# A change to a kernel

A Trainium2 kernel in raw Bass. Each change is traced through the code before it is run; then its result is given, and at the end why.

## The inputs

From the reference program:

~~~python
kernel_name = 'mk_sandwich_d1_jaxref_r8_2dea79'
~~~

The reference program's inputs, by name, type and shape:

~~~text
L0_attn_x: float32 [8, 256, 128]
L0_attn_Wk: float32 [128, 128]
L0_attn_bk: float32 [128]
L0_attn_Wq: float32 [128, 128]
L0_attn_bq: float32 [128]
L0_attn_Wv: float32 [128, 128]
L0_attn_bv: float32 [128]
L0_attn_Wlr: float32 [128, 1]
L0_attn_blr: float32 [1]
L0_attn_W1: float32 [128, 128]
L0_attn_b1: float32 [128]
L0_attn_W2: float32 [128, 128]
L0_attn_b2: float32 [128]
L0_ffn_ln_g: float32 [128]
L0_ffn_ln_b: float32 [128]
L0_ffn_rW: float32 [128, 8]
L0_ffn_rb: float32 [8]
L0_ffn_W1: float32 [8, 128, 256]
L0_ffn_b1: float32 [8, 256]
L0_ffn_W2: float32 [8, 256, 128]
L0_ffn_b2: float32 [8, 128]
~~~

## The kernel

This version passes the check below. Parts that the changes do not touch are left out, as marked.

~~~python
from contextlib import ExitStack
import concourse.bass as bass
from concourse import mybir
ALU = mybir.AluOpType
ACT = mybir.ActivationFunctionType
AX_X = mybir.AxisListType.X
F32 = mybir.dt.float32
F32R = mybir.dt.float32r
P = 128
BLOCK = 512
LN_EPS = 1e-5
LR = 0.01
WD = 0.01
MAX_ALR = 0.1
ADAM_EPS = 1e-8
def widths(D, E, HF):
    packs = []
    for names in ((("Wk", D), ("Wv", D), ("W1", D), ("Wlr", D), ("blr", 1), ("vectors", 7 + E * HF // D)),
                  (("W2", D), ("W2T", D), ("Wq", D), ("rW", E), ("rb", E), ("b2", D))):
        pack, first = {}, 0
# ... lines 21 to 25 left out
def memory_and_experts(nc, x, early, late, fW1, fW2, out):
    B, S, D = x.shape
    E, H, HF = fW1.shape
    N = B * S
    T = N // P
    NB = N // BLOCK
    TB = BLOCK // P
    C = HF // P
    assert D == P and H == P and T == NB * TB
    UB = E * C
    STEPS = NB * E
# ... lines 37 to 40 left out
    with ExitStack() as ctx:
        def sb(name, shape, dt=F32):
            return ctx.enter_context(nc.sbuf_tensor(name, shape, dt))
        def sem(name):
            return ctx.enter_context(nc.semaphore(name))
        bank = [ctx.enter_context(nc.psum_tensor(f"bank{i}", [P, BLOCK], F32)) for i in range(8)]
        x_tok = sb("x_tok", [P, T, D])
        xn_tok = sb("xn_tok", [P, T, D])
        x1_tok = xn_tok
        xnT = sb("xnT", [P, N])
        kT = sb("kT", [P, N])
        vT = sb("vT", [P, N])
        sig1 = sb("sig1", [P, N])
        s1 = sb("s1", [P, N])
        h1T = sb("h1T", [P, N])
        sig2 = sb("sig2", [P, N])
        s2 = sb("s2", [P, N])
        alrT = sb("alrT", [P, N])
        qT = sb("qT", [P, N])
# ... lines 60 to 62 left out
        dz1_tok = h1T[:].rearrange("p (t d) -> p t d", d=D)
        hvT, eT, dh1T = vT, vT, vT
        dpT = alrT
        dz2T, dz1T = sig2, sig1
# ... lines 67 to 73 stand in the diff
        z_lo = sb("z_lo", [P, N], F32R)
        fW_raw = sb("fW_raw", [P, E * HF])
        fW1_hi = sb("fW1_hi", [P, E * HF], F32R)
        fW1_lo = sb("fW1_lo", [P, E * HF], F32R)
        fW2_sb = sb("fW2_sb", [P, E * C * H])
        TE = TB * E
        w_parts = sb("w_parts", [P, NB, 4 * TE], F32R)
        wT = sb("wT", [P, NB * P], F32R)
        b2_raw = sb("b2_raw", [P, BLOCK])
        b2_diag = sb("b2_diag", [P, BLOCK], F32R)
# ... lines 84 to 86 left out
        G_RING = len(g_buf)
        y_tok = xnT[:].rearrange("p (t d) -> p t d", d=D)
        ident = sb("ident", [P, P])
# ... lines 90 to 92 left out
        def part(pack, at, name):
            first, width = at[name]
            return pack[:, first:first + width]
        wk_sb, wv_sb, w1_sb, wlr_b, blr_b, cols = (part(early_sb, early_at, n) for n in early_at)
# ... lines 97 to 103 stand in the diff
        bn = sb("bn", [P, 2])
        stats = sb("stats", [P, T, 6])
        LX, LR_, L1, LZ, LY = range(5)
        mv = sb("mv", [P, 5, T, 2])
        vpe = sb("vpe", [P, 5, T])
        rstd = sb("rstd", [P, 5, T])
        neg_shift = sb("neg_shift", [P, T])
        minus_half = sb("minus_half", [P, TB])
        TOP_K, SORTED = 2, 8
        NO_MATCH = -3.0e38
# ... lines 114 to 121 left out
        x_in = [sem(f"x_in{i}") for i in range(NB)]
        early_in, late_in, fw1_in, fw2_in = (sem(n) for n in ("early_in", "late_in", "fw1_in", "fw2_in"))
        out_done = sem("out_done")
        zeroed, ident_ready, half_ready, table_ready, rest_ready = (sem(n) for n in (
            "zeroed", "ident_ready", "half_ready", "table_ready", "rest_ready"))
        b2_zeroed, b2_in, b2_high, b2_ready, fw_hi_done, fw_lo_done = (sem(n) for n in (
            "b2_zeroed", "b2_in", "b2_high", "b2_ready", "fw_hi_done", "fw_lo_done"))
        dve_step = sem("dve_step")
        vpe_ready = [sem(f"vpe_ready{i}") for i in range(5)]
        rstd_ready = [sem(f"rstd_ready{i}") for i in range(5)]
        xn_ready, k_mm, kT_ready, v_mm, z1_mm, sig1_ready, nsig1_ready = (sem(n) for n in (
            "xn_ready", "k_mm", "kT_ready", "v_mm", "z1_mm", "sig1_ready", "nsig1_ready"))
        s1_done, h1_done, hv_done, alr_mm, alr_ready, z2_mm, sig2_ready, nsig2_ready, s2_done = (sem(n) for n in (
            "s1_done", "h1_done", "hv_done", "alr_mm", "alr_ready", "z2_mm", "sig2_ready", "nsig2_ready", "s2_done"))
        e_done, m2_done, dz2_done, dh1_mm, dh1_done, m1_done, dz1_done = (
            sem(n) for n in ("e_done", "m2_done", "dz2_done", "dh1_mm", "dh1_done", "m1_done", "dz1_done"))
# ... lines 138 to 152 stand in the diff
        LAG = {"dh1": -1, "dz2": -1, "z2": 0, "h1": 0, "n2": 0, "z1": 1, "alr": 0, "gw2": -1, "dz1": -1,
               "v": 1, "gw1": -1, "k": 0, "n1": 1, "kp": 2, "x": 3, "fw": 1}
        def wave(w):
            if w == NB:
                last = NB - 1
                yield from (("dh1", last), ("dz2", last), ("q", 0), ("gw2", last), ("dz1", last), ("q", 1),
                            ("gw1", last), ("q", 2), ("q", 3))
                return
            for what in WAVE:
                b = w + LAG[what]
                if 0 <= b < NB:
                    yield what, b
        TURNS = [("x", 0), ("x", 1), ("x", 2)]
        for w in range(NB + 1):
            TURNS += [step for step in wave(w) if step[0] in ("x", "k", "h1", "dz2", "dz1")]
        PARTS = [(TB * b, TB) for b in range(NB - 1)] + [(T - TB, TB // 2), (T - TB // 2, TB // 2)]
        def part_tiles(q):
            return slice(PARTS[q][0], sum(PARTS[q]))
# ... lines 171 to 187 stand in the diff
            return tensor[:, b * BLOCK:(b + 1) * BLOCK]
        def tok(tensor, b):
            return tensor[:, TB * b:TB * b + TB, :]
        def col(i):
            return cols[:, i:i + 1]
# ... lines 193 to 196 left out
        def _(sp):
            def load_x(b):
                sp.dma_start(tok(x_tok, b), tok(x_v, b)).then_inc(x_in[b], 16)
# ... lines 200 to 215 left out
            for q in range(len(PARTS)):
                sp.wait_ge(yn_done, q + 1)
                sp.dma_start(out_v[:, part_tiles(q), :], x1_tok[:, part_tiles(q), :]).then_inc(out_done, 16)
            sp.wait_ge(out_done, 16 * len(PARTS))
        @block.gpsimd
        def _(pool):
            pool.memset(ident[:], 0.0).then_inc(zeroed, 1)
# ... lines 223 to 225 left out
            pool.memset(minus_half[:], -0.5).then_inc(half_ready, 1)
            pool.wait_ge(half_ready, 1)
            def rsqrt(ln, b, where=None):
                where = where or slice(TB * b, TB * b + TB)
                pool.wait_ge(vpe_ready[ln], b + 1)
                pool.tensor_tensor(rstd[:, ln, where], vpe[:, ln, where],
                                   minus_half[:, 0:where.stop - where.start],
                                   ALU.pow).then_inc(rstd_ready[ln], 1)
            rsqrt(LX, 0)
            rsqrt(LX, 1)
            rsqrt(LX, 2)
            rsqrt(LX, 3)
# ... lines 238 to 262 stand in the diff
            for q in (NB - 1, NB):
                rsqrt(LY, q, part_tiles(q))
        @block.tensor
        def _(pe):
            def mm(out_, lhsT, rhs, start=True, stop=True):
                return pe.matmul(out_, lhsT, rhs, start=start, stop=stop)
            def transposed(kind, b, pieces):
# ... lines 270 to 272 left out
                for i in range(TB):
                    last = pe.transpose(bank[7][:, i * P:(i + 1) * P], pieces(i), ident[:])
                last.then_inc(tr_mm, 1)
            def feature_major_x(b):
                pe.wait_ge(xn_ready, b + 1)
                transposed("x", b, lambda i: xn_tok[:, TB * b + i, :])
            def token_major(kind, source, b, ready):
                pe.wait_ge(ready, b + 1)
                transposed(kind, b, lambda i: source[:, b * BLOCK + i * P:b * BLOCK + (i + 1) * P])
            def k_product(b):
                pe.wait_ge(tr_out, turn("x", b) + 1)
                if b:
                    pe.wait_ge(kT_ready, b)
                if b >= 2:
                    pe.wait_ge(alr_ready, b - 1)
# ... lines 288 to 298 stand in the diff
                mm(bank[2][:], wv_sb, cut(xnT, b)).then_inc(v_mm, 1)
            def alr_product(b):
                pe.wait_ge(kT_ready, min(b + 2, NB))
                if b:
                    pe.wait_ge(alr_ready, b)
                mm(bank[1][:], wlr_b, cut(xnT, b)).then_inc(alr_mm, 1)
            def z1_product(b):
# ... lines 306 to 309 left out
                mm(bank[3][:], w1_sb, cut(kT, b)).then_inc(z1_mm, 1)
            def z2_product(b):
# ... lines 312 to 317 left out
                mm(bank[5][:], w2_sb, cut(h1T, b)).then_inc(z2_mm, 1)
            def dh1_product(b):
                pe.wait_ge(dz2_done, b + 1)
                if b:
                    pe.wait_ge(dh1_done, b)
                mm(bank[6][:], w2T_sb, cut(dz2T, b)).then_inc(dh1_mm, 1)
            def gradient(into, left, right, b, kind, done):
                pe.wait_ge(tr_out, turn(kind, b) + 1)
                for t in tiles(b):
                    last = mm(into, left[:, t, :], right[:, t, :], start=(t == 0), stop=(t == T - 1))
                if b == NB - 1:
                    last.then_inc(done, 1)
            def keep_clock(scratch, count):
                for _ in range(count):
                    pe.transpose(bank[scratch][:, 0:P], ident[:], ident[:])
# ... lines 333 to 349 left out
                "gw2": lambda b: gradient(bank[0][:, 0:P], h1_tok, dz2_tok, b, "dz2", gw2_mm),
                "gw1": lambda b: gradient(bank[4][:, 0:P], k_tok, dz1_tok, b, "dz1", gw1_mm),
            }
            for w in range(NB + 1):
# ... lines 354 to 427 stand in the diff
                return mm(into, w_hi, a_lo, start=False, stop=stop)
            def hidden(n):
# ... lines 430 to 441 stand in the diff
                pe.wait_ge(g_done, C * m + C)
                if m >= len(Y_BANK):
                    pe.wait_ge(acc_done, m - len(Y_BANK) + 1)
                for i in range(TB):
                    if m == STEPS - 1:
                        into = bank[LAST_BANK[i // HALF]]
                        if i == HALF:
                            last.then_inc(y_mm, 1)
                    for c in range(C):
                        last = mm(into[:, i * P:(i + 1) * P], g_buf[(C * m + c) % G_RING][:, i * P:(i + 1) * P],
# ... lines 452 to 467 stand in the diff
                    b2_term(due(B2_TERM, slot))
# ... lines 469 to 477 stand in the diff
                    w_transpose(due(W_TR, slot))
        @block.scalar
        def _(act):
            def copy(dst, src, s, **kw):
                act.activation(dst, src, ACT.Identity, **kw).then_inc(s, 1)
            def sigmoid(b, product, source, into, bias, s):
                act.wait_ge(product, b + 1)
                act.activation(cut(into, b), source[:], ACT.Sigmoid, bias=bias).then_inc(s, 1)
            def one_less(b, sig, into, ready, read, s):
# ... lines 487 to 490 left out
                act.activation(into[:, slot * BLOCK:(slot + 1) * BLOCK], cut(sig, b), ACT.Identity,
                               scale=-1.0, bias=1.0).then_inc(s, 1)
            def transposed(kind, b, into):
                n = turn(kind, b)
                act.wait_ge(tr_mm, n + 1)
                act.activation(into, bank3(7), ACT.Identity).then_inc(tr_out, 1)
# ... lines 497 to 505 left out
            def sig2_out(b):
                sigmoid(b, z2_mm, bank[5], sig2, col(B2), sig2_ready)
            def nsig2_out(b):
                one_less(b, sig2, nsig2, sig2_ready, dz2_done, nsig2_ready)
            def fw1_high(piece):
                if piece == 0:
                    act.wait_ge(fw1_in, 16)
                s = slice(piece * E * HF // PIECES, (piece + 1) * E * HF // PIECES)
# ... lines 514 to 520 stand in the diff
            act.activation(gb_tmp[:, 0:1], minus_half[:, 0:1], ACT.Sigmoid).then_inc(table_ready, 1)
            xnT_out(0)
            act.wait_ge(early_in, 16)
            kT_out(0)
# ... lines 525 to 535 left out
                "dz2": lambda b: transposed("dz2", b, tok(dz2_tok, b)),
                "dz1": lambda b: transposed("dz1", b, tok(dz1_tok, b)),
            }
            for w in range(NB + 1):
# ... lines 540 to 572 stand in the diff
                    act.wait_ge(y_mm, (n - G_RING) // C + 1)
                act.activation(g_buf[n % G_RING], bank[H_BANK[n % len(H_BANK)]][:], ACT.Gelu,
# ... lines 575 to 581 stand in the diff
            for slot in range(-AHEAD, STEPS):
# ... lines 583 to 594 stand in the diff
                    wT_out(due(W_TR, slot))
        @block.vector
        def _(dve):
# ... lines 598 to 606 left out
            def run(*pieces):
                pieces = list(pieces)
                while pieces:
                    pieces = [p for p in pieces if next(p, "end") != "end"]
            def span(b):
                return slice(TB * b, TB * b + TB)
            def statistics(ln, where, source):
                for i, t in enumerate(where):
                    last = dve.bn_stats(stats[:, t, :], source(i, t))
                yield from link(last)
                for t in where:
                    last = dve.bn_aggr(mv[:, ln, t, :], stats[:, t, :])
                yield from link(last)
# ... lines 620 to 627 stand in the diff
            def x_stats(b):
                dve.wait_ge(x_in[b], 16)
                run(statistics(LX, tiles(b), lambda i, t: x_tok[:, t, :]))
# ... lines 631 to 637 stand in the diff
                                         in1=cut(sig1, b), op0=ALU.add, op1=ALU.mult).then_inc(s1_done, 1)
                dve.wait_ge(s1_done, b + 1)
                dve.tensor_tensor(cut(h1T, b), cut(s1, b), cut(kT, b), ALU.add).then_inc(h1_done, 1)
            def ring(tensor, b):
                slot = b % NSIG_RING
                return tensor[:, slot * BLOCK:(slot + 1) * BLOCK]
            def layer1_slope(b):
                dve.wait_ge(nsig1_ready, b + 1)
                dve.scalar_tensor_tensor(out=ring(nsig1, b), in0=cut(s1, b), scalar=1.0, in1=ring(nsig1, b),
                                         op0=ALU.subtract, op1=ALU.mult).then_inc(m1_done, 1)
            def target(b):
                dve.wait_ge(v_mm, b + 1)
                dve.wait_ge(h1_done, b + 1)
                dve.scalar_tensor_tensor(out=cut(hvT, b), in0=bank[2][:], scalar=col(BV), in1=cut(h1T, b),
                                         op0=ALU.add, op1=ALU.subtract).then_inc(hv_done, 1)
            def layer2(b):
                dve.wait_ge(sig2_ready, b + 1)
                dve.scalar_tensor_tensor(out=cut(s2, b), in0=bank[5][:], scalar=col(B2),
                                         in1=cut(sig2, b), op0=ALU.add, op1=ALU.mult).then_inc(s2_done, 1)
                dve.wait_ge(s2_done, b + 1)
                dve.wait_ge(hv_done, b + 1)
                dve.tensor_tensor(cut(eT, b), cut(hvT, b), cut(s2, b), ALU.subtract).then_inc(e_done, 1)
                dve.wait_ge(nsig2_ready, b + 1)
                dve.scalar_tensor_tensor(out=ring(nsig2, b), in0=cut(s2, b), scalar=1.0, in1=ring(nsig2, b),
                                         op0=ALU.subtract, op1=ALU.mult).then_inc(m2_done, 1)
                dve.wait_ge(e_done, b + 1)
                dve.wait_ge(alr_ready, b + 1)
                dve.scalar_tensor_tensor(out=cut(dpT, b), in0=cut(eT, b), scalar=-GRAD_SCALE,
                                         in1=cut(alrT, b), op0=ALU.mult, op1=ALU.mult).then_inc(dp_done, 1)
                dve.wait_ge(dp_done, b + 1)
                dve.wait_ge(m2_done, b + 1)
                dve.scalar_tensor_tensor(out=cut(dz2T, b), in0=ring(nsig2, b), scalar=1.0, in1=cut(dpT, b),
                                         op0=ALU.add, op1=ALU.mult,
                                         accum_out=gb[:, 1, b:b + 1]).then_inc(dz2_done, 1)
# ... lines 672 to 676 left out
            def layer1_back(b):
# ... lines 678 to 681 left out
                dve.scalar_tensor_tensor(out=cut(dz1T, b), in0=ring(nsig1, b), scalar=1.0, in1=cut(dh1T, b),
                                         op0=ALU.add, op1=ALU.mult,
                                         accum_out=gb[:, 0, b:b + 1]).then_inc(dz1_done, 1)
            def adam(new, old, g, tmp, rcp, ready):
                yield from link(dve.tensor_scalar(tmp, g, -1.0, ADAM_EPS, ALU.mult, ALU.add))
                yield from link(dve.scalar_tensor_tensor(out=tmp, in0=g, scalar=ADAM_EPS, in1=tmp, op0=ALU.add,
                                              op1=ALU.max))
                yield from link(dve.reciprocal(rcp, tmp))
                yield from link(dve.scalar_tensor_tensor(out=tmp, in0=g, scalar=-LR, in1=rcp, op0=ALU.mult, op1=ALU.mult))
                last = dve.scalar_tensor_tensor(out=new, in0=old, scalar=1.0 - LR * WD, in1=tmp,
                                                op0=ALU.mult, op1=ALU.add)
                last.then_inc(ready, 1)
# ... lines 694 to 714 left out
                    layer2(w)
            fw1_low(NB - 1)
            dve.wait_ge(late_in, 16)
# ... lines 718 to 768 stand in the diff
                    dve.wait_ge(rest_ready, 2)
                dve.wait_ge(lg_mm, b + 1)
                dve.tensor_tensor(lg[:, span(b), 0:E], bank[4][:, 0:TB * E].rearrange("p (t e) -> p t e", e=E),
                                  rb_b.unsqueeze(1).to_broadcast([P, TB, E]), ALU.add).then_inc(lg_read, 1)
                yield
                dve.wait_ge(lg_read, b + 1)
                for t in tiles(b):
                    last = dve.max(ranked[:, t, :], lg[:, t, 0:E])
# ... lines 777 to 781 left out
                dve.scalar_tensor_tensor(out=tok(gate, b),
                                         in0=pair_sum[:, span(b)].unsqueeze(2).to_broadcast([P, TB, E]),
                                         scalar=-0.5, in1=lg[:, span(b), 0:E], op0=ALU.mult,
                                         op1=ALU.add).then_inc(gate_in, 1)
                dve.wait_ge(dve_step, copied)
                for t in tiles(b):
                    last = dve.match_replace(marked[:, t, :], chosen[:, t, :], lg[:, t, :], -NO_MATCH)
                yield from link(last)
                yield from link(dve.tensor_tensor(tok(picked, b), marked[:, span(b), 0:E], lg[:, span(b), 0:E],
                                                  ALU.is_gt))
                yield from link(dve.tensor_scalar(tok(picked, b), tok(picked, b), 0.5, None, ALU.mult))
            def route(b):
                dve.wait_ge(gate_ready, b + 1)
                dve.scalar_tensor_tensor(out=tok(w_tok, b), in0=tok(gate, b), scalar=1.0, in1=tok(picked, b),
                                         op0=ALU.add, op1=ALU.mult).then_inc(w_ready, 1)
# ... lines 797 to 811 stand in the diff
                                                    in1=bank[B2_BANK][:, i * P:(i + 1) * P],
                                                    op0=ALU.mult, op1=ALU.add)
                last.then_inc(init_done, 1)
            def add_expert(m):
# ... lines 816 to 822 left out
                for i, t in enumerate(tiles(j)):
                    last = dve.scalar_tensor_tensor(out=y_tok[:, t, :],
# ... lines 825 to 827 left out
                last.then_inc(acc_done, 1)
            def add_last_expert(half):
                dve.wait_ge(y_mm, STEPS + half)
                dve.wait_ge(acc_done, STEPS - 1)
                for i in range(half * HALF, half * HALF + HALF):
                    t = T - TB + i
                    last = dve.scalar_tensor_tensor(out=y_tok[:, t, :],
# ... lines 835 to 837 left out
                last.then_inc(acc_done, 1)
            def y_stats(q):
                first, count = PARTS[q]
                dve.wait_ge(acc_done, (first // TB + 1) * E + (1 if q == NB else 0))
                yield from statistics(LY, range(first, first + count), lambda i, t: y_tok[:, t, :])
                plus_eps(LY, part_tiles(q))
            def y_norm(q):
                where = part_tiles(q)
                dve.wait_ge(rstd_ready[LY], q + 1)
                dve.wait_ge(centred, where.start // TB + 1)
                for t in range(where.start, where.stop):
                    last = dve.tensor_scalar(y_tok[:, t, :], y_tok[:, t, :], mv[:, LY, t, 0:1],
                                             rstd[:, LY, t:t + 1], ALU.subtract, ALU.mult)
# ... lines 851 to 886 stand in the diff
                    run(choose(due(CHOOSE, slot)))
                if due(ROUTE, slot):
                    run(route(due(ROUTE, slot)))
            add_last_expert(0)
            run(y_stats(NB - 1))
# ... lines 892 to 896 left out
def kernel(**inputs):
# ... lines 898 to 902 left out
    E, D, HF = a["ffn_W1"].shape
    vectors = [a[f"attn_{n}"] for n in ("bk", "bq", "bv", "b1", "b2")] + [a["ffn_ln_g"], a["ffn_ln_b"]]
    parts = {
# ... lines 906 to 928 left out
~~~

## The check

Each version is built for the chip and then run in the instruction-level simulator with its race detector on. The run must end, and the outputs must be finite and agree with the reference within bounds. A version can fail by a data race, a semaphore race, a deadlock, NaN or inf, wrong values, a read of memory that it has not written, or a refusal by the build. The simulator fills memory that was never written with NaN and refuses most reads of bytes that still belong to an earlier tile.

## Change 1, to the kernel above

~~~diff
--- before.py
+++ after.py
@@ -67,7 +67,7 @@
         NSIG_RING = 2
         nsig1 = sb("nsig1", [P, NSIG_RING * BLOCK])
         nsig2 = sb("nsig2", [P, NSIG_RING * BLOCK])
-        r_sig1, r_h1T, r_sig2, rT = s1, xnT, s2, vT
+        r_s1, r_h1T, r_s2, rT = s1, xnT, s2, vT
         zT = alrT
         zt_tok = h1_tok
         z_hi = sb("z_hi", [P, N], F32R)
@@ -97,7 +97,8 @@
         w2_sb, w2T_sb, wq_sb, rw_sb, rb_b, _ = (part(late_sb, late_at, n) for n in late_at)
         BK, BQ, BV, B1, B2, G, BB, FB1 = range(8)
         w1n, w2n = sb("w1n", [P, P]), sb("w2n", [P, P])
-        adam_tmp = sb("adam_tmp", [P, 2, P])
+        adam_tmp = sb("adam_tmp", [P, 4, P])
+        warm = sb("warm", [P, 1])
         gb = sb("gb", [P, 2, NB])
         gbs = sb("gbs", [P, 2])
         gb_tmp = sb("gb_tmp", [P, 2])
@@ -138,15 +139,15 @@
         tr_mm, tr_out, q_mm, qT_ready, gw2_mm, gw1_mm, w2n_ready, w1n_ready, bn_ready = (
             sem(n) for n in ("tr_mm", "tr_out", "q_mm", "qT_ready", "gw2_mm", "gw1_mm",
                              "w2n_ready", "w1n_ready", "bn_ready"))
-        rz1_mm, rsig1_ready, rh1_done, rz2_mm, rsig2_ready, r_done, r_tr = (sem(n) for n in (
-            "rz1_mm", "rsig1_ready", "rh1_done", "rz2_mm", "rsig2_ready", "r_done", "r_tr"))
+        rz1_mm, rs1_ready, rh1_done, rz2_mm, rs2_ready, r_done, r_tr = (sem(n) for n in (
+            "rz1_mm", "rs1_ready", "rh1_done", "rz2_mm", "rs2_ready", "r_done", "r_tr"))
         x1_ready, zt_ready, zt_tr, zT_ready, zhi_done, zlo_done = (
             sem(n) for n in ("x1_ready", "zt_ready", "zt_tr",
                              "zT_ready", "zhi_done", "zlo_done"))
         lg_mm, gate_in, gate_ready, w_ready, w_high, w_low, w_tr, wT_ready = (sem(n) for n in (
             "lg_mm", "gate_in", "gate_ready", "w_ready", "w_high", "w_low", "w_tr", "wT_ready"))
-        rs1_done, rs2_done, shift_ready, centred, lg_read, dp_done = (sem(n) for n in (
-            "rs1_done", "rs2_done", "shift_ready", "centred", "lg_read", "dp_done"))
+        shift_ready, centred, lg_read, dp_done = (sem(n) for n in (
+            "shift_ready", "centred", "lg_read", "dp_done"))
         h_mm, g_done, y_mm, b2_mm, init_done, acc_done, yn_done = (sem(n) for n in (
             "h_mm", "g_done", "y_mm", "b2_mm", "init_done", "acc_done", "yn_done"))
         WAVE = ["dh1", "dz2", "z2", "h1", "n2", "z1", "alr", "gw2", "dz1", "v", "gw1", "k", "n1", "kp", "x", "fw"]
@@ -171,17 +172,29 @@
         def turn(kind, b):
             return TURNS.index((kind, b))
         WARM_UP = 28
+        Q_BANK = (1, 2)
         H_BANK, Y_BANK, B2_BANK = (0, 1, 5), (6, 2), 3
         LAST_BANK = (4, 7)
         HALF = TB // 2
         AHEAD = 2
+        H_SUM, R_SUM = -5, -4
         NORM_R, RESIDUAL, NORM_Z, Y_STATS, Y_NORM, Z_LOW, CHOOSE, ROUTE = -2, -1, 0, 1, 2, 2, 4, 5
         R_TR, Z_TR, LOGITS, GATE, W_TR, B2_TERM = -2, 2, 3, 5, 7, 8
         CENTRE = 4
         def due(position, slot):
             b, rest = divmod(slot - position, E)
             return b + 1 if rest == 0 and 0 <= b < NB - 1 else None
-        RZ1, RZ2 = (0, 1, 2, 0), (3, 5, 6, 2)
+        RETRIEVED = [(0, HALF), (HALF, HALF)] + [(TB * b, TB) for b in range(1, NB)]
+        RZ1, RZ2 = (3, 5, 7, 5, 6), (6, 2, 3, 2, 6)
+        R_BANK, Z_BANK = (4, 0, 4, 4, 4), (7, 1, 7, 7, 7)
+        def piece_tiles(p):
+            return range(RETRIEVED[p][0], sum(RETRIEVED[p]))
+        def piece_span(p):
+            return slice(RETRIEVED[p][0], sum(RETRIEVED[p]))
+        def piece(tensor, p):
+            return tensor[:, RETRIEVED[p][0] * P:sum(RETRIEVED[p]) * P]
+        def piece_width(p):
+            return RETRIEVED[p][1] * P
         def tiles(b):
             return range(TB * b, TB * b + TB)
         def cut(tensor, b):
@@ -238,25 +251,29 @@
             pool.memset(lg[:], NO_MATCH).then_inc(rest_ready, 1)
             pool.memset(chosen[:], NO_MATCH).then_inc(rest_ready, 1)
             pool.memset(b2_raw[:], 0.0).then_inc(b2_zeroed, 1)
-            rsqrt(LR_, 0)
-            rsqrt(LZ, 0)
-            rsqrt(L1, 0)
             pool.wait_ge(b2_in, 16 * P // E)
+            pool.wait_ge(w1n_ready, 1)
             pool.tensor_scalar(b2_diag[:], b2_raw[:], 1.0, 0.0, ALU.mult, ALU.add).then_inc(b2_high, 1)
             pool.wait_ge(b2_high, 1)
-            for i, first in enumerate((TE, 3 * TE)):
-                rows = slice(first, first + TE)
-                pool.tensor_tensor(b2_diag[rows, :], b2_raw[rows, :], b2_diag[rows, :].bitcast(F32),
-                                   ALU.subtract).then_inc(b2_ready, 1)
-                pool.wait_ge(b2_ready, i + 1)
+            pool.tensor_tensor(b2_diag[2 * TE:, :], b2_raw[2 * TE:, :], b2_diag[2 * TE:, :].bitcast(F32),
+                               ALU.subtract).then_inc(b2_ready, 1)
+            pool.wait_ge(b2_ready, 1)
+            def piece_rsqrt(ln, p):
+                rsqrt(ln, p, piece_span(p))
+            piece_rsqrt(LR_, 0)
+            piece_rsqrt(LR_, 1)
+            piece_rsqrt(LZ, 0)
+            piece_rsqrt(L1, 0)
+            piece_rsqrt(LZ, 1)
+            piece_rsqrt(L1, 1)
             for slot in range(-AHEAD, STEPS):
                 b = due(NORM_R, slot)
                 if b:
-                    rsqrt(LR_, b)
+                    piece_rsqrt(LR_, b + 1)
                 b = due(RESIDUAL, slot)
                 if b:
-                    rsqrt(LZ, b)
-                    rsqrt(L1, b)
+                    piece_rsqrt(LZ, b + 1)
+                    piece_rsqrt(L1, b + 1)
                 b = due(Y_STATS, slot - E)
                 if b:
                     rsqrt(LY, b - 1)
@@ -288,11 +305,13 @@
                 mm(bank[1][:], wk_sb, cut(xnT, b)).then_inc(k_mm, 1)
             def q_product(b):
                 pe.wait_ge(late_in, 16)
-                if b:
-                    pe.wait_ge(qT_ready, b)
-                else:
+                if b == 0:
                     pe.wait_ge(alr_ready, NB)
-                mm(bank[1][:], wq_sb, cut(xnT, b)).then_inc(q_mm, 1)
+                if b == 1:
+                    pe.wait_ge(hv_done, NB)
+                if b >= len(Q_BANK):
+                    pe.wait_ge(qT_ready, b - len(Q_BANK) + 1)
+                mm(bank[Q_BANK[b % len(Q_BANK)]][:], wq_sb, cut(xnT, b)).then_inc(q_mm, 1)
             def v_product(b):
                 if b:
                     pe.wait_ge(hv_done, b)
@@ -354,74 +373,83 @@
                 for what, b in wave(w):
                     if what in steps:
                         steps[what](b)
-            def rz1_product(b):
-                if b == 0:
+            def rz1_product(p):
+                if p == 0:
                     pe.wait_ge(w1n_ready, 1)
-                pe.wait_ge(qT_ready, 1 if b == 0 else NB)
-                if b == 2:
-                    pe.wait_ge(hv_done, NB)
-                if b == NB - 1:
-                    pe.wait_ge(rs1_done, 1)
-                mm(bank[RZ1[b]][:], w1n[:], cut(qT, b)).then_inc(rz1_mm, 1)
-            def rz2_product(b):
-                pe.wait_ge(rh1_done, b + 1)
-                if b == 0:
+                pe.wait_ge(qT_ready, NB)
+                if p == 3:
+                    pe.wait_ge(rs1_ready, 2)
+                if p == 4:
+                    pe.wait_ge(rs2_ready, 1)
+                mm(bank[RZ1[p]][:, 0:piece_width(p)], w1n[:], piece(qT, p)).then_inc(rz1_mm, 1)
+            def rz2_product(p):
+                if p == 0:
                     pe.wait_ge(w2n_ready, 1)
                     pe.wait_ge(dh1_done, NB)
-                if b == NB - 1:
-                    pe.wait_ge(rs1_done, 3)
-                mm(bank[RZ2[b]][:], w2n[:], cut(r_h1T, b)).then_inc(rz2_mm, 1)
-            def r_transpose(b):
-                pe.wait_ge(r_done, b + 1)
-                if b:
-                    pe.wait_ge(lg_read, b)
-                for i in range(TB):
-                    last = pe.transpose(bank[4][:, i * P:(i + 1) * P],
-                                        rT[:, b * BLOCK + i * P:b * BLOCK + (i + 1) * P], ident[:])
+                pe.wait_ge(rh1_done, p + 1)
+                mm(bank[RZ2[p]][:, 0:piece_width(p)], w2n[:], piece(r_h1T, p)).then_inc(rz2_mm, 1)
+            def rz2_query(p):
+                if p == 2:
+                    pe.wait_ge(rs1_ready, 1)
+                if p == 3:
+                    pe.wait_ge(rs2_ready, 2)
+                if p == 4:
+                    pe.wait_ge(rs1_ready, 5)
+                mm(bank[RZ2[p]][:], w2n[:], piece(qT, p), start=True, stop=False)
+            def rz2_rest(p):
+                pe.wait_ge(rs1_ready, p + 1)
+                mm(bank[RZ2[p]][:], w2n[:], piece(r_s1, p), start=False, stop=True).then_inc(rz2_mm, 1)
+            def r_transpose(p):
+                pe.wait_ge(r_done, p + 1)
+                if p >= 2:
+                    pe.wait_ge(lg_read, p - 1)
+                for i, t in enumerate(piece_tiles(p)):
+                    last = pe.transpose(bank[R_BANK[p]][:, i * P:(i + 1) * P], rT[:, t * P:(t + 1) * P], ident[:])
                 last.then_inc(r_tr, 1)
-            def z_transpose(b):
-                pe.wait_ge(zt_ready, b + 1)
-                if b:
-                    pe.wait_ge(zhi_done, b)
-                    pe.wait_ge(wT_ready, b)
-                else:
-                    pe.wait_ge(dh1_done, NB)
-                for i, t in enumerate(tiles(b)):
-                    last = pe.transpose(bank[7][:, i * P:(i + 1) * P], zt_tok[:, t, :], ident[:])
+            def z_transpose(p):
+                pe.wait_ge(zt_ready, p + 1)
+                if p >= 2:
+                    pe.wait_ge(zT_ready, p)
+                    pe.wait_ge(wT_ready, p - 1)
+                for i, t in enumerate(piece_tiles(p)):
+                    last = pe.transpose(bank[Z_BANK[p]][:, i * P:(i + 1) * P], zt_tok[:, t, :], ident[:])
                 last.then_inc(zt_tr, 1)
             def logits(b):
-                pe.wait_ge(zT_ready, b + 1)
-                pe.wait_ge(x1_ready, b + 1)
+                pe.wait_ge(zT_ready, b + 2)
+                pe.wait_ge(x1_ready, b + 2)
                 for i, t in enumerate(tiles(b)):
                     last = mm(bank[4][:, i * E:(i + 1) * E], zT[:, t * P:(t + 1) * P], rw_sb)
                 last.then_inc(lg_mm, 1)
             def w_transpose(b):
                 pe.wait_ge(w_low, b + 1)
-                pe.wait_ge(zhi_done, b + 1)
+                pe.wait_ge(zT_ready, b + 2)
                 pe.transpose(bank[7][:, 0:P], w_parts[:, b, :].bitcast(F32), ident[:]).then_inc(w_tr, 1)
             def b2_term(b):
                 if b == 0:
-                    pe.wait_ge(b2_ready, 2)
-                    pe.wait_ge(rs2_done, 1)
+                    pe.wait_ge(b2_ready, 1)
+                    pe.wait_ge(rs2_ready, 3)
                 else:
                     pe.wait_ge(init_done, b)
                 pe.wait_ge(wT_ready, b + 1)
                 mm(bank[B2_BANK][:], wT[:, b * P:(b + 1) * P], b2_diag[:]).then_inc(b2_mm, 1)
             keep_clock(7, 6)
             rz1_product(0)
-            keep_clock(7, 8)
             rz1_product(1)
+            rz1_product(2)
             rz2_product(0)
-            rz1_product(2)
+            rz2_product(1)
+            rz2_query(2)
             r_transpose(0)
+            r_transpose(1)
             rz1_product(3)
-            keep_clock(7, 48)
-            rz2_product(1)
-            rz2_product(2)
+            rz1_product(4)
+            rz2_query(3)
+            rz2_rest(2)
+            rz2_rest(3)
             z_transpose(0)
-            keep_clock(3, 3)
-            rz2_product(3)
-            logits(0)
+            rz2_query(4)
+            z_transpose(1)
+            rz2_rest(4)
             def product3(into, w_hi, w_lo, a_hi, a_lo, start, stop):
                 mm(into, w_hi, a_hi, start=start, stop=False)
                 mm(into, w_lo, a_hi, start=False, stop=False)
@@ -430,12 +458,25 @@
                 j, i = divmod(n, UB)
                 s = slice(i * P, (i + 1) * P)
                 if i == 0:
-                    pe.wait_ge(zhi_done, j + 1)
-                    pe.wait_ge(zlo_done, j + 1)
+                    pe.wait_ge(zhi_done, j + 2)
+                    pe.wait_ge(zlo_done, j + 2)
+                if n == C:
+                    pe.wait_ge(rs1_ready, 4)
                 if n >= len(H_BANK):
                     pe.wait_ge(g_done, n - len(H_BANK) + 1)
                 product3(bank[H_BANK[n % len(H_BANK)]][:], fW1_hi[:, s], fW1_lo[:, s], cut(z_hi, j), cut(z_lo, j),
                          True, True).then_inc(h_mm, 1)
+            def first_hidden():
+                pe.wait_ge(x1_ready, 2)
+                pe.wait_ge(zT_ready, 2)
+                for c in range(C):
+                    s = slice(c * P, (c + 1) * P)
+                    mm(bank[H_BANK[c]][:], fW1_hi[:, s], cut(z_hi, 0), start=True, stop=False)
+                    mm(bank[H_BANK[c]][:], fW1_lo[:, s], cut(z_hi, 0), start=False, stop=False)
+                pe.wait_ge(zlo_done, 2)
+                for c in range(C):
+                    mm(bank[H_BANK[c]][:], fW1_hi[:, c * P:(c + 1) * P], cut(z_lo, 0),
+                       start=False, stop=True).then_inc(h_mm, 1)
             def output(m):
                 e = m % E
                 into = bank[Y_BANK[m % len(Y_BANK)]]
@@ -452,16 +493,17 @@
                                   fW2_sb[:, (e * C + c) * H:(e * C + c + 1) * H], start=(c == 0), stop=(c == C - 1))
                 last.then_inc(y_mm, 1)
             pe.wait_ge(fw_lo_done, PIECES)
-            pe.wait_ge(rs1_done, NB)
-            pe.wait_ge(rs2_done, 2)
             for slot in range(-AHEAD, STEPS):
-                if slot + AHEAD < STEPS:
+                if slot == -AHEAD:
+                    first_hidden()
+                    logits(0)
+                elif slot + AHEAD < STEPS:
                     for c in range(C):
                         hidden(C * (slot + AHEAD) + c)
                 if slot == 0:
                     w_transpose(0)
                     pe.wait_ge(fw2_in, 16)
-                    pe.wait_ge(rs2_done, NB)
+                    pe.wait_ge(rs2_ready, len(RETRIEVED))
                 if slot == 1:
                     b2_term(0)
                 if due(B2_TERM, slot):
@@ -469,9 +511,9 @@
                 if slot >= 0:
                     output(slot)
                 if due(R_TR, slot):
-                    r_transpose(due(R_TR, slot))
+                    r_transpose(due(R_TR, slot) + 1)
                 if due(Z_TR, slot):
-                    z_transpose(due(Z_TR, slot))
+                    z_transpose(due(Z_TR, slot) + 1)
                 if due(LOGITS, slot):
                     logits(due(LOGITS, slot))
                 if due(W_TR, slot):
@@ -514,7 +556,7 @@
                 copy(fW1_hi[:, s], fW_raw[:, s], fw_hi_done)
             def qT_out(b):
                 act.wait_ge(q_mm, b + 1)
-                copy(cut(qT, b), bank[1][:], qT_ready, bias=col(BQ))
+                copy(cut(qT, b), bank[Q_BANK[b % len(Q_BANK)]][:], qT_ready, bias=col(BQ))
             def alr_out(b):
                 sigmoid(b, alr_mm, bank[1], alrT, blr_b, alr_ready)
             act.wait_ge(half_ready, 1)
@@ -540,33 +582,41 @@
                 for what, b in wave(w):
                     if what in steps:
                         steps[what](b)
-            def rsig1_out(b):
-                if b == 0:
+            def silu1(p):
+                act.wait_ge(rz1_mm, p + 1)
+                if p == 0:
                     act.wait_ge(bn_ready, 1)
                     act.wait_ge(dz1_done, NB)
-                sigmoid(b, rz1_mm, bank[RZ1[b]], r_sig1, bn[:, 0:1], rsig1_ready)
-            def rsig2_out(b):
-                sigmoid(b, rz2_mm, bank[RZ2[b]], r_sig2, bn[:, 1:2], rsig2_ready)
-            def zT_out(b):
-                act.wait_ge(zt_tr, b + 1)
-                copy(cut(zT, b), bank[7][:], zT_ready, scale=col(G), bias=col(BB))
-                copy(cut(z_hi, b), bank[7][:], zhi_done, scale=col(G), bias=col(BB))
+                act.activation(piece(r_s1, p), bank[RZ1[p]][:, 0:piece_width(p)], ACT.Silu,
+                               bias=bn[:, 0:1]).then_inc(rs1_ready, 1)
+            def silu2(p):
+                act.wait_ge(rz2_mm, p + 1)
+                act.activation(piece(r_s2, p), bank[RZ2[p]][:, 0:piece_width(p)], ACT.Silu,
+                               bias=bn[:, 1:2]).then_inc(rs2_ready, 1)
+            def zT_out(p):
+                act.wait_ge(zt_tr, p + 1)
+                source = bank[Z_BANK[p]][:, 0:piece_width(p)]
+                copy(piece(z_hi, p), source, zhi_done, scale=col(G), bias=col(BB))
+                copy(piece(zT, p), source, zT_ready, scale=col(G), bias=col(BB))
             def gate_tanh(b):
                 act.wait_ge(gate_in, b + 1)
                 act.activation(tok(gate, b), tok(gate, b), ACT.Tanh).then_inc(gate_ready, 1)
             def wT_out(b):
                 act.wait_ge(w_tr, b + 1)
                 copy(wT[:, b * P:(b + 1) * P], bank[7][:, 0:P], wT_ready)
-            rsig1_out(0)
-            rsig1_out(1)
-            rsig2_out(0)
-            rsig1_out(2)
-            rsig1_out(3)
-            rsig2_out(1)
-            rsig2_out(2)
+            act.activation(warm[:], minus_half[:, 0:1], ACT.Silu).then_inc(table_ready, 1)
+            silu1(0)
+            silu1(1)
+            silu2(0)
+            silu2(1)
+            silu1(2)
+            silu1(3)
+            silu1(4)
+            silu2(2)
+            silu2(3)
             zT_out(0)
-            rsig2_out(3)
-            gate_tanh(0)
+            zT_out(1)
+            silu2(4)
             def gelu(n):
                 act.wait_ge(h_mm, n + 1)
                 if n >= G_RING:
@@ -575,7 +625,7 @@
                                bias=col(FB1 + n % UB)).then_inc(g_done, 1)
             def centre_residual(b):
                 act.wait_ge(init_done, b + 1)
-                act.wait_ge(shift_ready, b + 1)
+                act.wait_ge(shift_ready, b + 2)
                 for t in tiles(b):
                     last = act.activation(x1_tok[:, t, :], x1_tok[:, t, :], ACT.Identity, bias=neg_shift[:, t:t + 1])
                 last.then_inc(centred, 1)
@@ -583,12 +633,14 @@
                 if slot + AHEAD < STEPS:
                     for c in range(C):
                         gelu(C * (slot + AHEAD) + c)
+                if slot == -1:
+                    gate_tanh(0)
                 if slot == 0:
                     wT_out(0)
                 if slot >= 0 and slot % E == CENTRE:
                     centre_residual(slot // E)
                 if due(Z_TR, slot):
-                    zT_out(due(Z_TR, slot))
+                    zT_out(due(Z_TR, slot) + 1)
                 if due(GATE, slot):
                     gate_tanh(due(GATE, slot))
                 if due(W_TR, slot):
@@ -620,8 +672,8 @@
             def plus_eps(ln, where):
                 dve.tensor_scalar(vpe[:, ln, where], mv[:, ln, where, 1], LN_EPS, None,
                                   ALU.add).then_inc(vpe_ready[ln], 1)
-            def normalise(ln, b, into, source, scale):
-                for t in tiles(b):
+            def normalise(ln, where, into, source, scale):
+                for t in where:
                     last = dve.tensor_scalar(into[:, t, :], source[:, t, :], mv[:, ln, t, 0:1],
                                              scale[:, t:t + 1], ALU.subtract, ALU.mult)
                 return last
@@ -631,7 +683,7 @@
                 plus_eps(LX, span(b))
             def x_norm(b):
                 dve.wait_ge(rstd_ready[LX], b + 1)
-                normalise(LX, b, xn_tok, x_tok, rstd[:, LX, :]).then_inc(xn_ready, 1)
+                normalise(LX, tiles(b), xn_tok, x_tok, rstd[:, LX, :]).then_inc(xn_ready, 1)
             def layer1(b):
                 dve.wait_ge(sig1_ready, b + 1)
                 dve.scalar_tensor_tensor(out=cut(s1, b), in0=bank[3][:], scalar=col(B1),
@@ -718,51 +770,50 @@
             dve.wait_ge(gw2_mm, 1)
             dve.wait_ge(dz1_done, NB)
             run(link(dve.tensor_reduce(gbs[:], gb[:], AX_X, ALU.add)))
-            run(adam(w2n[:], w2_sb, bank[0][:, 0:P], adam_tmp[:, 0, :], adam_tmp[:, 1, :], w2n_ready),
-                adam(bn[:], cols[:, B1:B1 + 2], gbs[:], gb_tmp[:], gb[:, 0, 0:2], bn_ready))
-            dve.wait_ge(w2n_ready, 1)
+            second = adam(w2n[:], w2_sb, bank[0][:, 0:P], adam_tmp[:, 0, :], adam_tmp[:, 1, :], w2n_ready)
+            biases = adam(bn[:], cols[:, B1:B1 + 2], gbs[:], gb_tmp[:], gb[:, 0, 0:2], bn_ready)
+            for _ in range(4):
+                next(second)
+                next(biases)
+            run(biases)
             dve.wait_ge(gw1_mm, 1)
-            run(adam(w1n[:], w1_sb, bank[4][:, 0:P], adam_tmp[:, 0, :], adam_tmp[:, 1, :], w1n_ready))
-            dve.wait_ge(bn_ready, 1)
-            def retrieve1(b):
-                dve.wait_ge(rsig1_ready, b + 1)
-                dve.scalar_tensor_tensor(out=cut(r_sig1, b), in0=bank[RZ1[b]][:], scalar=bn[:, 0:1],
-                                         in1=cut(r_sig1, b), op0=ALU.add, op1=ALU.mult).then_inc(rs1_done, 1)
-                dve.wait_ge(rs1_done, b + 1)
-                dve.wait_ge(qT_ready, b + 1)
-                dve.tensor_tensor(cut(r_h1T, b), cut(r_sig1, b), cut(qT, b), ALU.add).then_inc(rh1_done, 1)
-            def retrieve2(b):
-                dve.wait_ge(rsig2_ready, b + 1)
-                dve.scalar_tensor_tensor(out=cut(r_sig2, b), in0=bank[RZ2[b]][:], scalar=bn[:, 1:2],
-                                         in1=cut(r_sig2, b), op0=ALU.add, op1=ALU.mult).then_inc(rs2_done, 1)
-                dve.wait_ge(rs2_done, b + 1)
-                dve.tensor_tensor(cut(rT, b), cut(r_sig2, b), cut(r_h1T, b), ALU.add).then_inc(r_done, 1)
-            def norm_r(b):
-                dve.wait_ge(r_tr, b + 1)
-                yield from statistics(LR_, tiles(b), lambda i, t: bank[4][:, i * P:(i + 1) * P])
-                plus_eps(LR_, span(b))
-            def residual(b):
-                dve.wait_ge(rstd_ready[LR_], b + 1)
-                for i, t in enumerate(tiles(b)):
-                    last = dve.scalar_tensor_tensor(out=x1_tok[:, t, :], in0=bank[4][:, i * P:(i + 1) * P],
+            run(adam(w1n[:], w1_sb, bank[4][:, 0:P], adam_tmp[:, 2, :], adam_tmp[:, 3, :], w1n_ready))
+            run(second)
+            def hidden_sum(p):
+                dve.wait_ge(rs1_ready, p + 1)
+                dve.wait_ge(qT_ready, NB)
+                dve.tensor_tensor(piece(r_h1T, p), piece(r_s1, p), piece(qT, p), ALU.add).then_inc(rh1_done, 1)
+            def retrieved_sum(p):
+                dve.wait_ge(rs2_ready, p + 1)
+                dve.wait_ge(rh1_done, p + 1)
+                dve.tensor_tensor(piece(rT, p), piece(r_s2, p), piece(r_h1T, p), ALU.add).then_inc(r_done, 1)
+            def norm_r(p):
+                dve.wait_ge(r_tr, p + 1)
+                yield from statistics(LR_, piece_tiles(p), lambda i, t: bank[R_BANK[p]][:, i * P:(i + 1) * P])
+                plus_eps(LR_, piece_span(p))
+            def residual(p):
+                where = piece_span(p)
+                dve.wait_ge(rstd_ready[LR_], p + 1)
+                for i, t in enumerate(piece_tiles(p)):
+                    last = dve.scalar_tensor_tensor(out=x1_tok[:, t, :], in0=bank[R_BANK[p]][:, i * P:(i + 1) * P],
                                                     scalar=rstd[:, LR_, t:t + 1], in1=x_tok[:, t, :],
                                                     op0=ALU.mult, op1=ALU.add)
                 last.then_inc(x1_ready, 1)
-                dve.scalar_tensor_tensor(out=neg_shift[:, span(b)], in0=mv[:, LR_, span(b), 0], scalar=-1.0,
-                                         in1=rstd[:, LR_, span(b)], op0=ALU.mult,
+                dve.scalar_tensor_tensor(out=neg_shift[:, where], in0=mv[:, LR_, where, 0], scalar=-1.0,
+                                         in1=rstd[:, LR_, where], op0=ALU.mult,
                                          op1=ALU.mult).then_inc(shift_ready, 1)
                 yield
-                dve.wait_ge(x1_ready, b + 1)
-                yield from statistics(L1, tiles(b), lambda i, t: x1_tok[:, t, :])
-                dve.tensor_scalar(vpe[:, LZ, span(b)], mv[:, L1, span(b), 1], 1.0 + LN_EPS, LN_EPS * LN_EPS,
+                dve.wait_ge(x1_ready, p + 1)
+                yield from statistics(L1, piece_tiles(p), lambda i, t: x1_tok[:, t, :])
+                dve.tensor_scalar(vpe[:, LZ, where], mv[:, L1, where, 1], 1.0 + LN_EPS, LN_EPS * LN_EPS,
                                   ALU.mult, ALU.add).then_inc(vpe_ready[LZ], 1)
-                plus_eps(L1, span(b))
-            def norm_z(b):
-                dve.wait_ge(rstd_ready[LZ], b + 1)
-                normalise(L1, b, zt_tok, x1_tok, rstd[:, LZ, :]).then_inc(zt_ready, 1)
-            def z_low(b):
-                dve.wait_ge(zhi_done, b + 1)
-                dve.tensor_tensor(cut(z_lo, b), cut(zT, b), cut(z_hi, b).bitcast(F32),
+                plus_eps(L1, where)
+            def norm_z(p):
+                dve.wait_ge(rstd_ready[LZ], p + 1)
+                normalise(L1, piece_tiles(p), zt_tok, x1_tok, rstd[:, LZ, :]).then_inc(zt_ready, 1)
+            def z_low(p):
+                dve.wait_ge(zT_ready, p + 1)
+                dve.tensor_tensor(piece(z_lo, p), piece(zT, p), piece(z_hi, p).bitcast(F32),
                                   ALU.subtract).then_inc(zlo_done, 1)
             def choose(b):
                 if b == 0:
@@ -797,15 +848,15 @@
                 yield
                 dve.wait_ge(w_ready, b + 1)
                 weight = tok(w_tok, b).rearrange("p t e -> p (t e)").unsqueeze(1).to_broadcast([P, 2, TE])
-                parts = w_parts[:, b, :].rearrange("p (i c) -> p i c", c=TE)
-                dve.tensor_scalar(parts[:, 0:2, :], weight, 1.0, None, ALU.mult).then_inc(w_high, 1)
+                parts = w_parts[:, b, :].rearrange("p (i k c) -> p i k c", i=2, c=TE)
+                dve.tensor_scalar(parts[:, :, 0, :], weight, 1.0, None, ALU.mult).then_inc(w_high, 1)
                 yield
                 dve.wait_ge(w_high, b + 1)
-                dve.tensor_tensor(parts[:, 2:4, :], weight, parts[:, 0:2, :].bitcast(F32),
+                dve.tensor_tensor(parts[:, :, 1, :], weight, parts[:, :, 0, :].bitcast(F32),
                                   ALU.subtract).then_inc(w_low, 1)
             def start_sum(j):
                 dve.wait_ge(b2_mm, j + 1)
-                dve.wait_ge(rstd_ready[L1], j + 1)
+                dve.wait_ge(rstd_ready[L1], j + 2)
                 for i, t in enumerate(tiles(j)):
                     last = dve.scalar_tensor_tensor(out=y_tok[:, t, :], in0=x1_tok[:, t, :],
                                                     scalar=rstd[:, L1, t:t + 1],
@@ -851,36 +902,40 @@
                 yield from link(last)
                 dve.tensor_tensor(x1_tok[:, where, :], x1_tok[:, where, :], y_tok[:, where, :],
                                   ALU.add).then_inc(yn_done, 1)
-            retrieve1(0)
-            retrieve1(1)
-            retrieve2(0)
+            hidden_sum(0)
+            hidden_sum(1)
+            retrieved_sum(0)
+            retrieved_sum(1)
             run(norm_r(0))
-            retrieve1(2)
+            run(norm_r(1))
             run(residual(0))
-            retrieve1(3)
+            run(residual(1))
             norm_z(0)
-            retrieve2(1)
-            retrieve2(2)
+            norm_z(1)
+            z_low(0)
+            z_low(1)
             run(choose(0))
-            z_low(0)
             run(route(0))
-            retrieve2(3)
             for slot in range(-AHEAD, STEPS):
                 if slot >= 0:
                     if slot % E == 0:
                         start_sum(slot // E)
                     if slot < STEPS - 1:
                         add_expert(slot)
+                if due(H_SUM, slot):
+                    hidden_sum(due(H_SUM, slot) + 1)
+                if due(R_SUM, slot):
+                    retrieved_sum(due(R_SUM, slot) + 1)
                 if due(NORM_R, slot):
-                    run(norm_r(due(NORM_R, slot)))
+                    run(norm_r(due(NORM_R, slot) + 1))
                 if due(RESIDUAL, slot):
-                    run(residual(due(RESIDUAL, slot)))
+                    run(residual(due(RESIDUAL, slot) + 1))
                 if due(NORM_Z, slot):
-                    norm_z(due(NORM_Z, slot))
+                    norm_z(due(NORM_Z, slot) + 1)
                 if due(Y_STATS, slot - E):
                     run(y_stats(due(Y_STATS, slot - E) - 1))
                 if due(Z_LOW, slot):
-                    z_low(due(Z_LOW, slot))
+                    z_low(due(Z_LOW, slot) + 1)
                 if due(Y_NORM, slot - E):
                     run(y_norm(due(Y_NORM, slot - E) - 1))
                 if due(CHOOSE, slot):
~~~

### Trace

1. The diff, hunk by hunk.
 - Renames to `r_s1`, `r_s2`; `adam_tmp` grows to 4 slabs; `warm` [P, 1] is new.
 - Semaphores `rs1_ready`, `rs2_ready` replace the sigmoid and product pairs.
 - Schedule constants: `Q_BANK`, `H_SUM, R_SUM = -5, -4`, five `RETRIEVED` pieces, new `RZ1`, `RZ2`, `R_BANK`, `Z_BANK`.
 - Pool: rsqrt per piece; `b2_diag` low half in one instruction after `w1n_ready`.
 - PE: q products over banks 1 and 2; split `rz2_query`/`rz2_rest`; `first_hidden`; piece indices shifted by one.
 - ACT: `Silu` evacuations; `zT_out` order swapped; `gate_tanh(0)` moves to slot -1.
 - DVE: the Adam generators interleave; `hidden_sum` and `retrieved_sum` replace the retrieve functions; `w_parts` changes layout; the loop gains two scheduled calls.

2. Sizes. `w_parts` has `4 * TE` columns and is transposed whole into `wT` rows, consistent with 4·TE = 128, so TE = 32 and E = 8 with TB = 4. The old four-entry `RZ1` gives NB = 4, so STEPS = 32. `RETRIEVED` is (0,2), (2,2), (4,4), (8,4), (12,4). `H_BANK[c]` in `first_hidden` and the guard `n == C` on bank 5 fit C = 2.

3. Q banks. Does q(1) overwrite an unread v product in bank 2? `pe.wait_ge(hv_done, NB)` comes first. For q(2) in bank 1, `qT_ready` 1 covers q(0); for q(3) in bank 2, `qT_ready` 2 covers q(1). This closes.

4. Adam interleave. Four `next` calls each put operations 1 to 4 of `second` and `biases` in the queue, with the generators' links between operations of one chain. `w1n` uses slabs 2 and 3, `second` uses 0 and 1, and bank 0 is read in operations 1, 2 and 4. The body of `link` is left out; nothing printed makes the suspended state share bytes. The removed DVE wait on `bn_ready` served readers of `bn` that are gone; ACT still has `act.wait_ge(bn_ready, 1)`.

5. Preamble banks on PE. rz1(0), (1), (2) use banks 3, 5, 7 after `w1n_ready` and `qT_ready` 4. rz2(0) in bank 6 waits `dh1_done` NB. rz2(1) uses bank 2, whose q products were read by `qT_ready` 4. `rz2_query(2)` in bank 3 waits `rs1_ready` 1. rz1(3) in bank 5 waits `rs1_ready` 2. rz1(4) in bank 6 waits `rs2_ready` 1. `rz2_query(3)` in bank 2 waits `rs2_ready` 2. `z_transpose(0)` in bank 7 follows `rz2_rest(2)`, which waited `rs1_ready` 3, the read of bank 7. `rz2_query(4)` in bank 6 waits `rs1_ready` 5. Each reuse has its reader's increment ahead of it.

6. Accumulation. `rz2_query(p)` has `start=True, stop=False` and `rz2_rest(p)` `start=False` on the same bank. The Trainium skill's PSUM page says a `first_mm` clears a whole bank per quadrant; no other matmul enters banks 3, 2 or 6 between the two halves of pieces 2, 3 and 4. The sum equals w2nᵀ(s1 + q), as `r_h1T` would give.

7. The new b2 layout. Parts become (i, k, c): columns 0 to 31 high, 32 to 63 low, then high and low again; `b2_diag[2 * TE:]` holds the remainder on rows 64 to 127. All four products high·high, low·high, high·low, low·low appear. Consistent.

8. Who supplies pieces 2, 3 and 4 of `rT`? The preamble calls `hidden_sum(0)`, `hidden_sum(1)`, `retrieved_sum(0)`, `retrieved_sum(1)`. So `r_done` stands at 2 after the preamble. The rest come from the loop:
 `if due(R_SUM, slot): retrieved_sum(due(R_SUM, slot) + 1)`.

9. Running `due` by hand: `b, rest = divmod(slot - position, E)`, returning b + 1 if rest is 0 and 0 <= b < 3. The loop is `range(-AHEAD, STEPS)`, starting at slot -2.
 - `R_SUM = -4`: slot -2 gives divmod(2, 8) = (0, 2), None. Slot -1 gives 3, None. Slot 4 gives (1, 0), so due = 2 and `retrieved_sum(3)`. Slot 12 gives `retrieved_sum(4)`. Slot 20 gives b = 3, None.
 - `H_SUM = -5`: first hit is slot 3, `hidden_sum(3)`; then slot 11, `hidden_sum(4)`.
 Piece 2 would need slots -5 and -4, which the loop never visits. Does another line issue `retrieved_sum(2)`? The printed preamble of DVE, from `hidden_sum(0)` to `run(route(0))`, has no such call, and no other engine increments `r_done`.

10. Does anything need `r_done` 3 earlier than slot 4? On PE, `R_TR = -2`: slot -2 gives divmod(0, 8) = (0, 0), due = 1, so `r_transpose(2)` runs at slot -2 and opens with `pe.wait_ge(r_done, 3)`. PE does reach it: `first_hidden` needs `x1_ready` 2, `zT_ready` 2 and `zlo_done` 2, all given by the preamble, and `logits(0)` needs only `x1_ready` 2 and `zT_ready` 2.

11. Follow DVE. `choose(0)` gets `lg_mm` 1 from `logits(0)` and raises `gate_in` 1. `route(0)` then waits `gate_ready` 1. On ACT, `gate_tanh(0)` sits at slot -1 after `gelu(2)` and `gelu(3)`, which wait `h_mm` 3 and 4. `first_hidden` raises `h_mm` only to 2; `hidden(2)` is issued at PE slot -1, behind `r_transpose(2)`. So DVE waits for ACT, ACT for PE, PE for `r_done` 3 from DVE.

12. Would DVE break the ring if `route(0)` passed? At slot -2, `due(NORM_R, -2)` is 1, so `norm_r(2)` waits `r_tr` 3, which is the increment of that blocked `r_transpose(2)`. The first later `r_done` increment is at slot 4, behind it. The ring closes a second way.

13. Forecast. The bank reuse and accumulation traced hold up. The certain failure, on any schedule, is the skipped piece 2: PE stops at `r_done` 3 in slot -2, ACT at `h_mm` 3, DVE at `gate_ready` 1. No output is stored before this, and as these waits can never be met, the run should end as a deadlock rather than with wrong numbers.

Verdict before the run: it deadlocks (chance of passing: 3 in 100).

### Result

The version deadlocked.

~~~text
DeadlockException: Deadlock detected!
simulate(): machine quiescent with 41 timeline(s) still parked — deadlock:
  core 0 I-127: parked on SemWait { wait: SyncWait { sync_type: semaphore, id: 122, ant_name: Some("vpe_ready1"), wait_mode: sem_ge_imm, wait_value: Some(3), wait_reg: None }, receive_overhead_ns: 35 }
  core 0 I-1293: parked on SemWait { wait: SyncWait { sync_type: semaphore, id: 188, ant_name: Some("h_mm"), wait_mode: sem_ge_imm, wait_value: Some(3), wait_reg: None }, receive_overhead_ns: 8 }
[cut]
~~~

## Trying a fix

Step 9 found it: the loop's H_SUM and R_SUM hits for piece 2 precede slot -2. In the cut message, `vpe_ready1` 3 is Pool awaiting `norm_r(2)`; `h_mm` 3 is ACT's `gelu(2)`. A repair must issue both piece-2 sums before `route(0)`.

~~~diff
--- before.py
+++ after.py
@@ -915,4 +915,6 @@
             z_low(0)
             z_low(1)
+            hidden_sum(2)
+            retrieved_sum(2)
             run(choose(0))
             run(route(0))
~~~

The two calls raise `rh1_done` and `r_done` to 3, so `r_transpose(2)` passes and PE reaches `hidden(2)`. Their own waits, `rs1_ready` 3 and `rs2_ready` 3, need only PE and ACT work queued before `zT_out(0)`, so no new ring appears. Pieces 3 and 4 keep slots 3, 4, 11 and 12. The main risk is a race or wrong value that the early stop hid, for instance around `zT_ready` standing in for `zhi_done`. Chance of passing: 85 in 100.

The patched version passed the check.

The pass confirms that the two preamble calls let the run end with agreeing outputs; the patched version was not run on a chip. The patch cures the fault and adds no wait on another engine that `choose(0)` did not already imply: `logits(0)`, which `choose(0)` awaits, already follows `silu2(2)`. The cause's "must issue both piece-2 sums before `route(0)`" holds only with `R_TR = -2` and `gate_tanh(0)` behind `gelu(3)`: with `r_transpose(2)` placed behind `hidden(3)`, the sums could follow `route(0)`, ahead of `norm_r(2)`. Pieces 3 and 4 need no mending.

## Why change 1 failed

A stage that the `due` loop issues must have its first slot at or after -2 (`range(-AHEAD, STEPS)`), or that piece has to stand in the preamble. Before the change the DVE preamble issued `retrieve1` and `retrieve2` for blocks 0 to 3, so `r_done` stood at NB before the loop; the change left the preamble only pieces 0 and 1.

A chip would hang too: the Trainium skill's page Debugging Trainium Hangs names unsatisfiable semaphore waits as a cause.

The trace in hindsight. The deciding steps are 8 and 9, which count the skipped piece, with 10 to 12 closing the ring. The message bears out the `h_mm` 3 park; PE's park on `r_done` 3 and DVE's on `gate_ready` 1 are not among the printed lines of the cut message, so they rest on the code and on the patch that passed. The Pool park on `vpe_ready1` 3 was not forecast but follows from steps 11 and 12: DVE stops ahead of `norm_r(2)`. Step 4 rests on the left-out body of `link`: that four `next` calls issue operations 1 to 4 is a guess there. The patched version keeps the bank choices, the split accumulation and the new `w_parts` layout, and the check raised no complaint about what steps 3 to 7 examine.

To carry over. When constants place stages in a software-pipelined loop, compute each first slot and compare it with the loop's start: work due before it must stand in the preamble, or the loop must start earlier, or the constants must change so that the first slot is at or after the start. Then check that the consumer's wait does not precede, on its own queue, work that the producer needs.
